# A change to a kernel

A Trainium2 kernel in raw Bass. Each change is traced through the code before it is run; then its result is given, and at the end why.

## The inputs

From the reference program:

~~~python
kernel_name = 'mk_adaln_attn_ffn_d1_seqx_r8_23c13e'
~~~

The reference program's inputs, by name, type and shape:

~~~text
x: float32 [32, 32, 256]
cond_2048: float32 [32, 256]
L0_cond_ada_w: float32 [256, 1536]
L0_cond_ada_b: float32 [1536]
L0_cond_qkv_w: float32 [256, 6144]
L0_cond_qkv_b: float32 [6144]
L0_cond_out_w: float32 [2048, 256]
L0_cond_out_b: float32 [256]
L0_cond_ffn_w1: float32 [256, 1024]
L0_cond_ffn_b1: float32 [1024]
L0_cond_ffn_w2: float32 [1024, 256]
L0_cond_ffn_b2: float32 [256]
L0_attn_Wz: float32 [256, 256]
L0_attn_bz: float32 [256]
L0_attn_Wn: float32 [256, 256]
L0_attn_bn: float32 [256]
L0_cond2_coupling: float32 [256, 256]
L0_cond2_bias: float32 [256]
L0_ffn_Wr: float32 [16, 256]
L0_ffn_br: float32 [16]
L0_ffn_W1: float32 [1024, 256]
L0_ffn_W2: float32 [256, 1024]
~~~

## The kernel

This version passes the check below. Parts that the changes do not touch are left out, as marked.

~~~python
from contextlib import ExitStack
import concourse.bass as bass
from concourse import mybir
ALU = mybir.AluOpType
ACT = mybir.ActivationFunctionType
F32 = mybir.dt.float32
F16 = mybir.dt.float16
BF16 = mybir.dt.bfloat16
I32 = mybir.dt.int32
ROOT_SEED = 0x5F3759DF
AX_X = mybir.AxisListType.X
P = 128
B, T, D = 32, 32, 256
N = B * T
KB = D // P
# ... lines 16 to 18 left out
HALF = N // 2
NH = N // HALF
# ... lines 21 to 23 left out
MB = MLP // P
NBLK, TOPK = 16, 4
# ... lines 26 to 28 left out
UNROLL = 4
STAGE_H = (0.5 * DT, 0.5 * DT, DT, DT / 6.0)
BIG = 3.0e38
# ... lines 32 to 50 left out
NBANK = 5
# ... lines 52 to 60 left out
def build(nc, xtok, xT, condT, ada_w, vecs, gate_b, out_b, gate_rows, br, wqk, wv, wo, ffn_w1, ffn_w2, wzT, wnT, coupT, wrT, w1T, w2T, out):
    with ExitStack() as ctx:
        def sb(name, shape, dt=F32):
            return ctx.enter_context(nc.sbuf_tensor(name, shape, dt))
        def sem(name):
            return ctx.enter_context(nc.semaphore(name))
        bank = [ctx.enter_context(nc.psum_tensor(f"bank{i}", [P, 512], F32)) for i in range(NBANK)]
        score = ctx.enter_context(nc.psum_tensor("score", [P, 2, 512], F32))
        spare = ctx.enter_context(nc.psum_tensor("spare", [P, 512], F32))
        x_sb = sb("x_sb", [P, KB, N])
# ... lines 71 to 79 left out
        wz_sb = sb("wz_sb", [P, KB, D])
        wn_sb = sb("wn_sb", [P, KB, D])
# ... lines 82 to 90 left out
        ada = sb("ada", [P, 6, KB, B])
        centred = sb("centred", [P, KB, HALF])
        square = sb("square", [P, KB, HALF])
        var = sb("var", [P, NH, HALF])
        rstd = sb("rstd", [P, NH, HALF])
# ... lines 96 to 101 stand in the diff
        v_sb = big[:, 4096:8192].bitcast(F16).rearrange("p (g c n) -> p g c n", g=G, c=2)
        adaw_sb = big[:, 4096:4096 + KB * 6 * D].rearrange("p (k n) -> p k n", k=KB)
        drive = sb("drive", [P, KB, N])
        drive_flat = drive[:].rearrange("p k n -> p (k n)")
        ao_sb = sb("ao_sb", [P, QUAD, N])
# ... lines 107 to 109 left out
        x3 = ao_sb[:, 2:4]
        gate_tok = drive_flat.rearrange("p (g n) -> p g n", n=D)
        gate_row = rstd[0:B, 0, 0:D]
        gate_bias = rstd[0:B, 0, D:2 * D]
        out_bias = rstd[:, 1, 0:D]
        xtok_of = (centred[:].rearrange("p k (g n) -> p (k g) n", n=D), square[:].rearrange("p k (g n) -> p (k g) n", n=D))
# ... lines 116 to 138 left out
        hb = sb("hb", [P, KB])
        b2_scaled = sb("b2_scaled", [P, KB])
        bn_neg = sb("bn_neg", [P, KB])
        bn_twice = sb("bn_twice", [P, KB])
        nn_ = sb("nn_", [P, HALF])
        tz = sb("tz", [P, HALF])
        tz_of = (tz[:], var[:, 0])
        nn_of = (nn_[:], var[:, 1])
        wscale = tz
        tn = sb("tn", [P, HALF])
        heads_of = (nn_[:], tn[:])
        nneg_of = (tn[:], square[:, 0])
        npos = sb("npos", [P, HALF])
        za = sb("za", [P, HALF])
        zb = square[:, 1]
        f1_pair = wqk_sb[:].rearrange("p j k w d -> p (j k w d)").bitcast(F16).rearrange("p (c n) -> p c n", c=2)
        f2_parts = (wv_sb[:].rearrange("p k n -> p (k n)").bitcast(F16), wo_sb[:].rearrange("p j n -> p (j n)").bitcast(F16))
        w1_pair = f2_sb[:].rearrange("p m n -> p (m n)").bitcast(F16).rearrange("p (c n) -> p c n", c=2)
        w2_pair = f1_sb[:].rearrange("p k n -> p (k n)").bitcast(F16).rearrange("p (c n) -> p c n", c=2)
        h_half = big[:, 0:MB * P].rearrange("p (a n) -> p a n", a=2)
        h_pair = big[:, MB * P:2 * MB * P].bitcast(F16).rearrange("p (c m n) -> p c m n", c=2, m=MB)
        hid_pair = big[:, :].bitcast(F16).rearrange("p (m c n) -> p m c n", m=MB, c=2)
        gelu_of = (npos[:], za[:])
        drive_pair = sb("drive_pair", [P, 2, T, KB * B], F16)
        c2_shifted = sb("c2_shifted", [P, KB])
        scaled_eye = sb("scaled_eye", [P, P], F16)
        qs = sb("qs", [P, 3, KB, B])
        ps = sb("ps", [P, KB * B])
        pscaled = sb("pscaled", [P, 5, KB * B])
        q_group = sb("q_group", [P, KB, UNROLL, B])
        q_flat = q_group[:].rearrange("p k t b -> p k (t b)")
        th16 = sb("th16", [P, KB * B], F16)
        th32 = sb("th32", [P, KB * B])
        thlo = sb("thlo", [P, KB * B], F16)
        sq = sb("sq", [P, KB * B])
        cub = sb("cub", [P, KB * B])
        base = sb("base", [P, KB * B])
        lin = sb("lin", [P, 3, KB * B])
        pacc = sb("pacc", [P, KB * B])
        qn = sb("qn", [P, KB, B])
# ... lines 179 to 212 left out
        full = [sem(f"full{i}") for i in range(NBANK)]
        free = [sem(f"free{i}") for i in range(NBANK)]
# ... lines 215 to 247 left out
        x3_ready = sem("x3_ready")
        gate_in = sem("gate_in")
        z_used = sem("z_used")
        drive_high = sem("drive_high")
# ... lines 252 to 257 stand in the diff
        q_high_ready = sem("q_high_ready")
        q_low_ready = sem("q_low_ready")
        q_clipped = sem("q_clipped")
        logits_done = sem("logits_done")
# ... lines 262 to 267 left out
        h_low_ready = sem("h_low_ready")
        out_full = sem("out_full")
        th16_ready = sem("th16_ready")
        th32_ready = sem("th32_ready")
# ... lines 272 to 276 left out
        AFTER = NQUAD * USES_PER_PASS
# ... lines 278 to 280 left out
        USE_GRU = [AFTER + 3 * KB + 2 * MB, AFTER + 6 * KB + 2 * MB]
# ... lines 282 to 289 left out
        def bank_of(use):
            return use % NBANK
        def count_of(use, start=0):
            return start * (USES_PER_PASS // NBANK) + use // NBANK + 1
# ... lines 294 to 310 left out
        class Own:
            def __init__(self, eng, semaphore):
                self.eng, self.sem, self.n, self.base = eng, semaphore, 0, 0
            def step(self, ins):
                ins.then_inc(self.sem, 1)
                self.n += 1
            def wait(self):
                self.eng.wait_ge(self.sem, self.base + self.n)
# ... lines 319 to 321 left out
        def _(sp):
# ... lines 323 to 334 left out
            sp.dma_start(x_sb[:], xT).then_inc(xT_loaded, 16)
            for dst, src in ((br_sb, br), (f1_sb, ffn_w1), (f2_sb, ffn_w2), (wz_sb, wzT), (wn_sb, wnT),
                             (coup_sb, coupT), (wr_sb, wrT), (w1_sb, w1T), (w2_sb, w2T)):
                sp.dma_start(dst[:], src).then_inc(late_loaded, 16)
# ... lines 339 to 392 left out
        def _(act):
# ... lines 394 to 429 left out
            for i in range(NQUAD):
                def high(use, dst, bias=None):
                    act.wait_ge(full[bank_of(use)], i * NPAR + count_of(use))
                    src = bank[bank_of(use)][:]
                    if bias is None:
                        ins = nc.scalar.activation(dst, src, ACT.Copy)
                    else:
                        ins = nc.scalar.activation(dst, src, ACT.Identity, bias=bias)
# ... lines 438 to 447 left out
                def exps(j):
                    act.wait_ge(shifted, i * QUAD + j + 1)
                    nc.scalar.activation(pe_[:], sc[:], ACT.Exp, scale=SCALE / WSCALE ** 2).then_inc(exp_ready, 1)
# ... lines 451 to 509 left out
            def empty(use, dst, func, bias=0.0, scale=1.0):
                act.wait_ge(full[bank_of(use)], count_of(use))
                nc.scalar.activation(dst, bank[bank_of(use)][:], func, bias=bias, scale=scale
                                     ).then_inc(free[bank_of(use)], 1)
            nc.scalar.activation(eps_log[:], eps[:], ACT.Sqrt)
            act.wait_ge(tok_var_ready, 1 + G // 2)
            nc.scalar.activation(tok_std[:, 0:G // 2], tok_mv[:, 0:G // 2, 1], ACT.Sqrt, bias=eps[:]).then_inc(tok_std_ready, 1)
            nc.scalar.activation(eps_gelu[:], eps[:], ACT.Gelu)
            def normalise_x2(h):
                act.wait_ge(tok_scale_ready, h + 1)
                for g in range(h * G // 2, (h + 1) * G // 2):
                    nc.scalar.activation(x2_norm[:, g], acc[:, g], ACT.Identity, bias=tok_shift[:, g:g + 1],
                                         scale=tok_rstd[:, g:g + 1]).then_inc(x2_normed, 1)
            def empty_x2(h):
                for k in range(KB):
                    use = USE_X2[h] + k
                    act.wait_ge(full[bank_of(use)], count_of(use))
                    nc.scalar.activation(x3[:, k, h * HALF:(h + 1) * HALF], bank[bank_of(use)][:], ACT.Copy
                                         ).then_inc(free[bank_of(use)], 1)
# ... lines 529 to 531 left out
            for h in range(NH):
                for m in range(MB):
# ... lines 534 to 536 left out
                    if n == MB:
                        x1_high(NH + 1)
# ... lines 539 to 541 left out
                    if n >= 2:
                        act.wait_ge(hid_low_ready, n - 1)
                    use = USE_F1[h] + m
                    empty(use, gelu_of[n % 2], ACT.Gelu, bias=v_("ffn_b1", m), scale=1.0 / WSCALE)
                    act.wait_ge(free[bank_of(use)], count_of(use) + 1)
# ... lines 547 to 576 stand in the diff
                nc.scalar.activation(pscaled[:, j], ps[:], ACT.Copy, scale=PSCALE[j]).then_inc(p_scaled, 1)
            def gelu(half):
                nc.scalar.activation(h_half[:, half], bank[half][:], ACT.Gelu, scale=1.0 / WSCALE).then_inc(h_ready, 1)
            def expand(half):
                blocks = slice(half * NBLK // 2, (half + 1) * NBLK // 2)
                nc.scalar.activation(dropx[:, half * MLP // 2:(half + 1) * MLP // 2].rearrange("p (c r) -> p c r", c=NBLK // 2),
                                     dropped[:, blocks].unsqueeze(2).broadcast_to([P, NBLK // 2, MLP // NBLK]), ACT.Copy
                                     ).then_inc(dropx_ready, 1)
            def high_half(half):
                nc.scalar.activation(h_pair[:, 0, 4 * half:4 * half + 4].rearrange("p m n -> p (m n)"), h_half[:, half],
                                     ACT.Copy).then_inc(h_high_ready, 1)
# ... lines 588 to 597 stand in the diff
                            scale_p(j)
                    if s == 1:
                        scale_p(4)
                    if n == 1:
                        act.wait_ge(q_clipped, i * UNROLL + 1)
# ... lines 603 to 606 left out
                    if n in GELU_AT:
                        half = GELU_AT.index(n)
                        act.wait_ge(hidden_full, i * 2 + half + 1)
                        gelu(half)
                    if n in HIGH_AT:
# ... lines 612 to 617 stand in the diff
            for half in range(2):
                expand(half)
            for half in range(2):
                act.wait_ge(hidden_full, 2 * (T // UNROLL) + half + 1)
                gelu(half)
                act.wait_ge(h_ready, 2 * (T // UNROLL) + half + 1)
                high_half(half)
        @block.tensor
        def _(pe):
            def mm(dst, lhsT, rhs, start, stop, **kw):
                return nc.tensor.matmul(dst, lhsT, rhs, start=start, stop=stop, **kw)
            def parts3(dst, a, b):
                return sum3(dst, ((a, b),))
            def sum3(dst, operands, start=True, stop=True):
                for n, (a, b) in enumerate(operands):
# ... lines 633 to 643 left out
            ada_chunks(spare, 0, 2 * KB).then_inc(ada_summed, 1)
# ... lines 645 to 656 left out
            ada_chunks(spare[:, D:], 3 * KB, 6 * KB).then_inc(ada2_summed, 1)
            with pe.Fori(0, NQUAD) as i:
                def fill(use):
                    pe.wait_ge(free[bank_of(use)], i * NPAR + count_of(use))
                    return bank[bank_of(use)]
                def taken(use):
                    pe.wait_ge(free[bank_of(use)], i * NPAR + count_of(use) + 1)
                def project(j):
                    pe.wait_ge(split_ready, i * NSPLIT + SPLIT_ORDER.index(("qk", j)) + 1)
                    weights = wqk_pair[:, j % 2].rearrange("p c (k w d) -> p c k w d", k=KB, w=2)
                    for h in range(NH):
                        pe.wait_ge(x1_ready, h + 1)
                        for w in range(2):
                            use = USE_PROJ[j] + h * 2 + w
                            dst = fill(use)
                            sum3(dst[:], [(weights[:, :, k, w], x1_pair[:, :, k, h * HALF:(h + 1) * HALF])
                                          for k in range(KB)]).then_inc(full[bank_of(use)], 1)
# ... lines 674 to 683 left out
                def values(*gs):
                    if gs[0] == 0:
                        pe.wait_ge(split_ready, i * NSPLIT + SPLIT_ORDER.index(("v", 1)) + 1)
                    for g in gs:
                        use = USE_V[g]
                        dst = fill(use)
                        sum3(dst[:], [(x1_pair[:, :, k, g * P:(g + 1) * P], wv_pair[:, :, k]) for k in range(KB)]
                             ).then_inc(full[bank_of(use)], 1)
                def mix(j):
# ... lines 693 to 696 left out
                    for h in range(NH):
                        use = USE_PV[j] + h
                        dst = fill(use)
# ... lines 700 to 702 left out
                        last.then_inc(full[bank_of(use)], 1)
                def out_project(pair, c, js):
                    use = USE_OUT[pair][c]
                    first, end = js[0] == 2 * pair, js[-1] == 2 * pair + 1
# ... lines 707 to 712 left out
                    dst = fill(use) if first else bank[bank_of(use)]
                    for g in (2 * c, 2 * c + 1):
                        for n, j in enumerate(js):
                            at, begin = dst[:, g % 2 * D:(g % 2 + 1) * D], first and n == 0 and g % 2 == 0
# ... lines 717 to 720 left out
                    if end:
                        last.then_inc(full[bank_of(use)], 1)
# ... lines 723 to 747 left out
            def fill(use):
                pe.wait_ge(free[bank_of(use)], count_of(use))
                return bank[bank_of(use)]
            def product(use, weights, rhs, nk):
                dst = fill(use)
                for k in range(nk):
                    last = mm(dst[:], weights(k), rhs(k), k == 0, k == nk - 1)
                last.then_inc(full[bank_of(use)], 1)
            def turn_x2(h):
                for k in range(KB):
                    dst = fill(USE_X2[h] + k)
# ... lines 759 to 761 left out
                    last.then_inc(full[bank_of(USE_X2[h] + k)], 1)
# ... lines 763 to 774 left out
            def hidden_layer(h):
                pe.wait_ge(x1_ready, NH + h + 1)
                if h == 0:
                    pe.wait_ge(mlp_split, 4)
                weights = f1_pair.rearrange("p c (k n) -> p c k n", k=KB)
                for m in range(MB):
                    dst = fill(USE_F1[h] + m)
                    sum3(dst[:], [(weights[:, :, k, m * P:(m + 1) * P], x1_pair[:, :, k, h * HALF:(h + 1) * HALF])
                                  for k in range(KB)]).then_inc(full[bank_of(USE_F1[h] + m)], 1)
            def output_layer(h):
                if h == 0:
                    pe.wait_ge(mlp_split, 8)
                dst = [fill(USE_F2[h] + ob) for ob in range(KB)]
                order = [(m, ob) for m in range(MB) for ob in range(KB)]
                if h == NH - 1:
                    order.sort(key=lambda pair: pair[1])
                for m, ob in order:
                    pe.wait_ge(hid_low_ready, h * MB + m + 1)
                    s = slice(m * D + ob * P, m * D + (ob + 1) * P)
                    hi, lo = (hid_pair[:, m, c, h * HALF:(h + 1) * HALF] for c in range(2))
                    mm(dst[ob][:], f2_parts[0][:, s], hi, m == 0, False)
                    mm(dst[ob][:], f2_parts[0][:, s], lo, False, False)
                    last = mm(dst[ob][:], f2_parts[1][:, s], hi, False, m == MB - 1)
                    if m == MB - 1:
                        last.then_inc(full[bank_of(USE_F2[h] + ob)], 1)
            def gates(h):
                pe.wait_ge(x3_ready, (h + 1) * KB)
                for ob in range(KB):
# ... lines 803 to 808 stand in the diff
            output_layer(0)
# ... lines 810 to 816 stand in the diff
                return mm(bank[m // 4][:, m % 4 * P:(m % 4 + 1) * P], w, (q_low if c == 1 else q_high)[:, k],
                          part % 24 == 0, False, skip_group_check=True)
            def drop(m):
                last = mm(bank[m // 4][:, m % 4 * P:(m % 4 + 1) * P], dropx[:, m * P:(m + 1) * P], ident[:], False, True,
                          skip_group_check=True)
                if m % 4 == 3:
                    last.then_inc(hidden_full, 1)
            def second_layer(part):
                m, ob, c = part // 6, part % 6 // 3, part % 3
                at = m * D + ob * P
                last = mm(bank[2 + ob][:, 0:P], w2_pair[:, c // 2, at:at + P], h_pair[:, c % 2, m],
                          m == 0 and c == 0, m == MB - 1 and c == 2, skip_group_check=True)
# ... lines 829 to 836 left out
            pe.wait_ge(drive_low, KB * NH)
            with pe.Fori(0, T // UNROLL) as i:
                for n in range(4 * UNROLL):
                    dst = score[:, n % 2]
                    for c in range(2):
                        mm(dst[:, 0:KB * B], scaled_eye[:],
                           drive_pair[:, c, bass.ds(i * UNROLL + n // 4, 1)].rearrange("p a n -> p (a n)"), c == 0, False,
                           skip_group_check=True)
                    pe.wait_ge(th16_ready, i * (4 * UNROLL) + n + 1)
                    for parts, src, ready in ((coup_parts, th16, None), (coup_parts[0:1], thlo, lo_ready)):
                        if ready is not None:
                            pe.wait_ge(ready, i * (4 * UNROLL) + n + 1)
# ... lines 849 to 854 left out
                    for what, part in FILL[n]:
                        if what == "logits":
                            if part == 0:
                                pe.wait_ge(q_clipped, i * UNROLL + 1)
# ... lines 859 to 867 left out
                        else:
                            m = part // 6
                            if part % 6 == 0 and m != 4:
                                pe.wait_ge(h_low_ready, i * MB + (m + 4 if n > 8 else m - 4))
                            second_layer(part)
                    if n == 4 * UNROLL - 1:
                        pe.wait_ge(h_low_ready, i * MB + MB)
# ... lines 875 to 878 left out
            for part in range(FILL[0][0][1], 6 * MB):
                if part % 6 == 0 and part >= 30:
                    pe.wait_ge(h_low_ready, last_iter * MB + part // 6 - 4)
# ... lines 882 to 890 left out
            for part in range(6 * MB):
                if part % 6 == 0:
                    pe.wait_ge(h_low_ready, last_iter * MB + part // 6 + 4)
                second_layer(part)
        @block.vector
        def _(dve):
            own = Own(dve, dve_step)
            V = nc.vector
            V.memset(sq[:, 0:1], 0.0).then_inc(free[NBANK - 1], 1)
            V.memset(eps[:], LN_EPS).then_inc(eps_ready, 1)
            own.step(V.memset(lg[:, NBLK:], BIG))
            def mod(c, k, h):
                nb = HALF // T
                return ada[:, c, k, h * nb:(h + 1) * nb].unsqueeze(2).broadcast_to([P, nb, T])
            def tok(ap):
                return ap.rearrange("p (b t) -> p b t", t=T)
# ... lines 907 to 909 left out
            for g in range(G):
                if g == 0:
                    own.wait()
                ins = V.bn_aggr(tok_mv[:, g], tok_stats[:, g])
# ... lines 914 to 1064 left out
            for i in range(NQUAD):
# ... lines 1066 to 1071 left out
                def low(use, hi, lo, bias=None):
                    pairs[0] += 1
                    dve.wait_ge(high_ready, i * PAIRS + pairs[0])
                    if bias is None:
                        ins = V.tensor_tensor(lo, bank[bank_of(use)][:], hi, ALU.subtract)
                    else:
                        ins = V.scalar_tensor_tensor(lo, bank[bank_of(use)][:], bias, hi, ALU.add, ALU.subtract)
# ... lines 1079 to 1117 left out
                def add_heads(pair, c):
                    use = USE_OUT[pair][c]
                    a = pair_of(c)
                    dve.wait_ge(full[bank_of(use)], i * NPAR + count_of(use))
                    V.tensor_tensor(a, bank[bank_of(use)][:], a, ALU.add).then_inc(free[bank_of(use)], 1)
# ... lines 1123 to 1186 left out
            def hidden_lows(h):
                for m in range(MB):
# ... lines 1189 to 1195 left out
                    hi, lo = (hid_pair[:, m, c, h * HALF:(h + 1) * HALF] for c in range(2))
                    dve.wait_ge(hid_high_ready, n + 1)
                    V.tensor_tensor(lo, gelu_of[n % 2], hi, ALU.subtract).then_inc(hid_low_ready, 1)
                if h == 0:
                    x1_low(1)
            def wait_full(use):
                dve.wait_ge(full[bank_of(use)], count_of(use))
            def residual(h):
                s = slice(h * HALF, (h + 1) * HALF)
                for ob in range(KB):
                    use = USE_F2[h] + ob
                    wait_full(use)
                    tmp = centred[:, ob]
                    dve.wait_ge(free[bank_of(USE_X2[h] + ob)], count_of(USE_X2[h] + ob) + 1)
                    V.scalar_tensor_tensor(tok(tmp), tok(bank[bank_of(use)][:]), b2_scaled[:, ob:ob + 1], mod(GATE2, ob, h),
# ... lines 1211 to 1251 stand in the diff
            hidden_lows(0)
            dve.wait_ge(late_loaded, 9 * 16)
            own.step(V.tensor_scalar(coup_rest[:], coup_sb[:], CSCALE, None, ALU.mult))
            own.wait()
            own.step(V.tensor_copy(coup_parts[0][:], coup_rest[:]))
            own.wait()
            own.step(V.tensor_tensor(coup_parts[1][:], coup_rest[:], coup_parts[0][:], ALU.subtract))
            own.wait()
            V.tensor_scalar(bn_neg[:], v_("bn"), -1.0, None, ALU.mult).then_inc(coup_ready, 1)
            V.tensor_scalar(bn_twice[:], v_("bn"), 2.0, None, ALU.mult).then_inc(coup_ready, 1)
            V.tensor_scalar(hb[:], v_("bz"), 0.5, None, ALU.mult).then_inc(coup_ready, 1)
            mlp_lows(8, 9, 10, 11)
# ... lines 1264 to 1274 stand in the diff
                return ap.rearrange("p (k b) -> p k b", k=KB)
            def mark(ins):
                own.step(ins)
                return own.n
            def low(t, s):
                dve.wait_ge(th32_ready, 4 * t + s + 1)
                V.tensor_tensor(thlo[:], th32[:], th16[:], ALU.subtract).then_inc(lo_ready, 1)
            def stage(t, s, own_q, q, linear, ready, second=None, third=None, late=False):
                squared = mark(V.tensor_tensor(kb(sq[:]), q, q, ALU.mult))
                if second:
                    second()
                if late:
                    low(t, s)
                dve.wait_ge(dve_step, squared)
                cubed = mark(stt(kb(cub[:]), kb(sq[:]), -3.0 - 3.0 * own_q / STAGE_H[s], q, ALU.add, ALU.mult))
# ... lines 1290 to 1300 left out
                stt(qs[:, s] if s < 3 else qn[:], kb(score[:, s % 2, 0:KB * B]), STAGE_H[s] / CSCALE, kb(base[:]),
                    ALU.mult, ALU.add).then_inc(q_ready, 1)
            def top_k(n, step):
                if step == 0:
                    dve.wait_ge(logits_done, n + 1)
                    ins = V.tensor_tensor(lg[:, 0:NBLK], spare[:, 0:NBLK], br_sb[:], ALU.add)
                else:
                    dve.wait_ge(topk_step, 3 * n + step)
                    if step == 1:
                        ins = V.max(top8[:], lg[:])
                    elif step == 2:
                        ins = V.match_replace(lgr[:], top8[:], lg[:], -BIG)
                    else:
                        V.tensor_scalar(dropped[:], lgr[:, 0:NBLK], -BIG, DROP, ALU.not_equal, ALU.mult
# ... lines 1315 to 1321 stand in the diff
                a, b = (0, P) if part is None else (part * P // 2, (part + 1) * P // 2)
                ins = V.tensor_tensor(h_pair[:, 1, m, a:b], h_half[:, m // 4, m % 4 * P + a:m % 4 * P + b],
                                      h_pair[:, 0, m, a:b], ALU.subtract)
                if part != 0:
                    ins.then_inc(h_low_ready, 1)
            def put_out(g, ob):
                if ob == 0:
                    dve.wait_ge(out_full, g + 3)
                V.scalar_tensor_tensor(osb[:, ob, g * P:(g + 1) * P].rearrange("p (t b) -> p t b", b=B),
                                       bank[2 + ob][:, 0:P].rearrange("p (t b) -> p t b", b=B), 1.0 / WSCALE,
                                       drive[:, ob].rearrange("p (b t) -> p t b", t=T)[:, g * UNROLL:(g + 1) * UNROLL],
                                       ALU.mult, ALU.add).then_inc(out_ready, 1)
            def group_work(n, at, slot):
                if at == 4:
# ... lines 1336 to 1349 left out
            def clip_q(t):
                dve.wait_ge(q_ready, 4 * t + 1)
                if t % UNROLL == 1:
                    dve.wait_ge(logits_done, t // UNROLL + 1)
                    dve.wait_ge(q_low_ready, KB * (t // UNROLL + 1))
                V.tensor_scalar(q_group[:, :, (t - 1) % UNROLL], qn[:], CLAMP, -CLAMP, ALU.min, ALU.max
                                ).then_inc(q_clipped, 1)
            def split_q(n, k):
                dve.wait_ge(q_high_ready, n + 1)
                V.tensor_tensor(q_low[:, k], q_flat[:, k], q_high[:, k], ALU.subtract).then_inc(q_low_ready, 1)
            summed = None
            for t in range(T):
# ... lines 1362 to 1365 left out
                def line(n, q, row, j=None):
                    src = kb(pscaled[:, j] if j is not None else lin[:, n])
# ... lines 1368 to 1371 left out
                    lined[n] = mark(stt(kb(lin[:, n]), q, row, src, ALU.mult, ALU.add))
                def add_p(q, row):
                    if added[0] is None:
                        scaled(4)
                        src = pscaled[:, 4]
                    else:
                        dve.wait_ge(dve_step, added[0])
                        src = pacc[:]
                    added[0] = mark(stt(kb(pacc[:]), q, row, kb(src), ALU.mult, ALU.add))
                if t:
                    dve.wait_ge(dve_step, summed)
                    summed = mark(stt(kb(pacc[:]), q3, ROWS[4][4], kb(pacc[:]), ALU.mult, ALU.add))
                clip_q(t)
                if t:
                    dve.wait_ge(dve_step, summed)
# ... lines 1387 to 1393 stand in the diff
                      second=lambda: line(1, q0, 1.0 - H2 * ROWS[2][1], 2),
                      third=lambda: line(2, q0, -1.0 / 3.0 - H6 * ROWS[3][1], 3))
                line(1, q1, -H2 * ROWS[2][2])
                dve.wait_ge(q_ready, 4 * t + 3)
                stage(t, 2, 0.0, q2, lin[:, 1], lambda: dve.wait_ge(dve_step, lined[1]),
                      second=lambda: line(2, q1, 1.0 / 3.0 - H6 * ROWS[3][2]),
                      third=lambda: line(2, q2, 2.0 / 3.0 - H6 * ROWS[3][3]))
                add_p(q0, ROWS[4][1])
                dve.wait_ge(q_ready, 4 * t + 4)
                stage(t, 3, 1.0 / 3.0, q3, lin[:, 2], lambda: dve.wait_ge(dve_step, lined[2]),
                      second=lambda: add_p(q1, ROWS[4][2]),
                      third=lambda: add_p(q2, ROWS[4][3]))
                summed = added[0]
            n = T // UNROLL
# ... lines 1408 to 1462 left out
~~~

## The check

Each version is built for the chip and then run in the instruction-level simulator with its race detector on. The run must end, and the outputs must be finite and agree with the reference within bounds. A version can fail by a data race, a semaphore race, a deadlock, NaN or inf, wrong values, a read of memory that it has not written, or a refusal by the build. The simulator fills memory that was never written with NaN and refuses most reads of bytes that still belong to an earlier tile. The race detector takes semaphore waits and drains, with what follows from them, as order. Queue order serves between TensorE's matmuls and transposes, except in the row-tile case below; on another engine it does not order a compute instruction's write after an earlier compute instruction's read, whatever the distance. It also counts as data races, when nothing orders them, two engines on one PSUM bank and 32-partition quadrant, reads included; two matmuls from different row tiles of one tiling mode into one bank and quadrant; and two Pool instructions in which different Q7 cores both read or both write the same 16 partitions, the cores being counted from each operand's start partition. A wait on an engine's compute instruction covers its earlier compute instructions. Most reads of SBUF or PSUM bytes last written under another tensor's name are refused, padding included.

## Change 1, to the kernel above

~~~diff
--- before.py
+++ after.py
@@ -96,6 +96,7 @@
         eps = sb("eps", [P, 1])
         eps_log = sb("eps_log", [P, 1])
         eps_gelu = sb("eps_gelu", [P, 1])
+        one_half = sb("one_half", [P, 1])
         x1 = sb("x1", [P, KB, N])
         big = sb("big", [P, 2 * 4096])
         qk_sb = big[:, 0:4096].bitcast(F16).rearrange("p (r w c n) -> p r w c n", r=2, w=2, c=2)
@@ -252,6 +253,9 @@
         drive_low = sem("drive_low")
         eye_ready = sem("eye_ready")
         tn_ready = sem("tn_ready")
+        half_full = sem("half_full")
+        half_ready = sem("half_ready")
+        za_ready = sem("za_ready")
         q_ready = sem("q_ready")
         clip_ready = sem("clip_ready")
         p_scaled = sem("p_scaled")
@@ -547,30 +551,56 @@
                     nc.scalar.activation(hid_pair[:, m, 0, h * HALF:(h + 1) * HALF], gelu_of[n % 2], ACT.Copy
                                          ).then_inc(hid_high_ready, 1)
             act.wait_ge(coup_ready, 3)
-            def drive_bias(n):
+            def drive_bias(n, used, times=slice(0, T)):
                 h, ob = n // KB, n % KB
                 nb = B // NH
-                act.wait_ge(z_used, n + 1)
-                nc.scalar.activation(drive_pair[:, 0, :, ob * B + h * nb:ob * B + (h + 1) * nb],
-                                     drive[:, ob, h * HALF:(h + 1) * HALF].rearrange("p (b t) -> p t b", t=T),
+                act.wait_ge(z_used, used)
+                nc.scalar.activation(drive_pair[:, 0, times, ob * B + h * nb:ob * B + (h + 1) * nb],
+                                     drive[:, ob, h * HALF:(h + 1) * HALF].rearrange("p (b t) -> p t b", t=T)[:, times],
                                      ACT.Identity, bias=c2_shifted[:, ob:ob + 1]).then_inc(drive_high, 1)
-            n = 0
-            for h in range(NH):
-                for ob in range(KB):
-                    use = USE_GRU[h] + 2 * ob
-                    if n >= 2:
-                        act.wait_ge(z_used, n - 1)
-                    act.wait_ge(full[bank_of(use)], count_of(use))
-                    nc.scalar.activation(nneg_of[n % 2], bank[bank_of(use)][:], ACT.Relu, bias=bn_neg[:, ob:ob + 1], scale=-1.0
-                                         ).then_inc(gate_in, 1)
-                    empty(use, nn_of[n % 2], ACT.Relu, bias=bn_twice[:, ob:ob + 1], scale=2.0)
-                    act.wait_ge(gate_in, n + 1)
-                    nc.scalar.activation(nneg_of[n % 2], nneg_of[n % 2], ACT.Tanh, scale=-0.5).then_inc(tn_ready, 1)
-                    empty(use + 1, tz_of[n % 2], ACT.Tanh, bias=hb[:, ob:ob + 1], scale=0.5)
-                    if n:
-                        drive_bias(n - 1)
-                    n += 1
-            drive_bias(n - 1)
+            def relu_pair(n, piece, cols, ob, ready):
+                src = bank[bank_of(USE_GRU[n // KB] + 2 * ob)]
+                nc.scalar.activation(nneg_of[n % 2][:, cols], src[:, cols], ACT.Relu, bias=bn_neg[:, ob:ob + 1], scale=-1.0
+                                     ).then_inc(gate_in, 1)
+                nc.scalar.activation(nn_of[n % 2][:, cols], src[:, cols], ACT.Relu, bias=bn_twice[:, ob:ob + 1], scale=2.0
+                                     ).then_inc(ready, 1)
+                act.wait_ge(gate_in, piece + 1)
+                nc.scalar.activation(nneg_of[n % 2][:, cols], nneg_of[n % 2][:, cols], ACT.Tanh, scale=-0.5
+                                     ).then_inc(tn_ready, 1)
+            def gate_tanh(n, cols, ob, ready):
+                nc.scalar.activation(tz_of[n % 2][:, cols], bank[bank_of(USE_GRU[n // KB] + 2 * ob + 1)][:, cols], ACT.Tanh,
+                                     bias=hb[:, ob:ob + 1], scale=0.5).then_inc(ready, 1)
+            def wait_product(use):
+                act.wait_ge(full[bank_of(use)], count_of(use))
+            every, first_half, second_half = slice(0, HALF), slice(0, HALF // 2), slice(HALF // 2, HALF)
+            for ob in range(KB):
+                use = USE_GRU[0] + 2 * ob
+                wait_product(use)
+                relu_pair(ob, ob, every, ob, free[bank_of(use)])
+                wait_product(use + 1)
+                gate_tanh(ob, every, ob, free[bank_of(use + 1)])
+            drive_bias(0, 1)
+            drive_bias(1, 2)
+            use = USE_GRU[1]
+            act.wait_ge(half_full, 1)
+            relu_pair(2, 2, first_half, 0, half_ready)
+            wait_product(use + 1)
+            gate_tanh(2, first_half, 0, half_ready)
+            wait_product(use)
+            relu_pair(2, 3, second_half, 0, free[bank_of(use)])
+            gate_tanh(2, second_half, 0, free[bank_of(use + 1)])
+            wait_product(use + 2)
+            relu_pair(3, 4, every, 1, free[bank_of(use + 2)])
+            wait_product(use + 3)
+            gate_tanh(3, every, 1, free[bank_of(use + 3)])
+            act.wait_ge(free[bank_of(use + 3)], count_of(use + 3) + 1)
+            nc.scalar.activation(za[:], tz_of[1], ACT.Identity, bias=one_half[:], scale=-0.5).then_inc(za_ready, 1)
+            drive_bias(2, 4)
+            act.wait_ge(q_ready, 1)
+            nc.scalar.activation(th16[:], qn[:].rearrange("p k b -> p (k b)"), ACT.Tanh).then_inc(th16_ready, 1)
+            nc.scalar.activation(th32[:], qn[:].rearrange("p k b -> p (k b)"), ACT.Tanh).then_inc(th32_ready, 1)
+            drive_bias(3, 5, slice(0, UNROLL))
+            drive_bias(3, 5, slice(UNROLL, T))
             ROWS = recovery_rows()
             PSCALE = [-h * row[0] for h, row in zip(STAGE_H, ROWS)] + [ROWS[4][0]]
             def scale_p(j):
@@ -588,10 +618,6 @@
             with act.Fori(0, T // UNROLL) as i:
                 for u, s in ((u, s) for u in range(UNROLL) for s in range(4)):
                     n = 4 * u + s
-                    act.wait_ge(q_ready, i * (4 * UNROLL) + n + 1)
-                    src = (qs[:, s - 1] if s else qn[:]).rearrange("p k b -> p (k b)")
-                    nc.scalar.activation(th16[:], src, ACT.Tanh).then_inc(th16_ready, 1)
-                    nc.scalar.activation(th32[:], src, ACT.Tanh).then_inc(th32_ready, 1)
                     if s == 0:
                         act.wait_ge(p_ready, i * UNROLL + u + 1)
                         for j in range(4):
@@ -612,6 +638,10 @@
                         half = HIGH_AT.index(n)
                         act.wait_ge(h_ready, i * 2 + half + 1)
                         high_half(half)
+                    act.wait_ge(q_ready, i * (4 * UNROLL) + n + 2)
+                    src = (qs[:, s] if s < 3 else qn[:]).rearrange("p k b -> p (k b)")
+                    nc.scalar.activation(th16[:], src, ACT.Tanh).then_inc(th16_ready, 1)
+                    nc.scalar.activation(th32[:], src, ACT.Tanh).then_inc(th32_ready, 1)
             act.wait_ge(q_clipped, T + 1)
             nc.scalar.activation(q_high[:], q_flat, ACT.Copy).then_inc(q_high_ready, 1)
             act.wait_ge(dropped_ready, T // UNROLL + 1)
@@ -803,6 +833,20 @@
                     for w, weights in enumerate((wn_sb, wz_sb)):
                         product(USE_GRU[h] + 2 * ob + w, lambda k: weights[:, k, ob * P:(ob + 1) * P],
                                 lambda k: x3[:, k, h * HALF:(h + 1) * HALF], KB)
+            def last_gates():
+                dst = [fill(USE_GRU[1] + w) for w in range(2)]
+                pe.wait_ge(x3_ready, KB + 1)
+                for w, weights in enumerate((wn_sb, wz_sb)):
+                    mm(dst[w][:], weights[:, 0, 0:P], x3[:, 0, HALF:N], True, False, skip_group_check=True)
+                pe.wait_ge(x3_ready, 2 * KB)
+                mm(dst[0][:, 0:HALF // 2], wn_sb[:, 1, 0:P], x3[:, 1, HALF:HALF + HALF // 2], False, False,
+                   skip_group_check=True).then_inc(half_full, 1)
+                mm(dst[1][:], wz_sb[:, 1, 0:P], x3[:, 1, HALF:N], False, True, skip_group_check=True
+                   ).then_inc(full[bank_of(USE_GRU[1] + 1)], 1)
+                mm(dst[0][:, HALF // 2:HALF], wn_sb[:, 1, 0:P], x3[:, 1, HALF + HALF // 2:N], False, True,
+                   skip_group_check=True).then_inc(full[bank_of(USE_GRU[1])], 1)
+                for w, weights in enumerate((wn_sb, wz_sb)):
+                    product(USE_GRU[1] + 2 + w, lambda k: weights[:, k, P:2 * P], lambda k: x3[:, k, HALF:N], KB)
             hidden_layer(0)
             turn_normed(1)
             turn_x2(1)
@@ -810,7 +854,7 @@
             hidden_layer(1)
             gates(0)
             output_layer(1)
-            gates(1)
+            last_gates()
             def hidden(part):
                 m, k, c = part // 6, part % 6 // 3, part % 3
                 w = w1_pair[:, c // 2, k * MLP + m * P:k * MLP + (m + 1) * P]
@@ -1211,41 +1255,43 @@
                                            ALU.add, ALU.mult).then_inc(free[bank_of(use)], 1)
                     dve.wait_ge(free[bank_of(use)], count_of(use) + 1)
                     V.tensor_tensor(x3[:, ob, s], x3[:, ob, s], tmp, ALU.add).then_inc(x3_ready, 1)
-            def min_gru(h):
-                s = slice(h * HALF, (h + 1) * HALF)
-                for ob in range(KB):
-                    n = h * KB + ob
-                    use = USE_GRU[h] + 2 * ob
-                    twice, four = npos[:], zb
-                    dve.wait_ge(tn_ready, n + 1)
-                    dve.wait_ge(free[bank_of(use)], count_of(use) + 1)
-                    own.step(V.scalar_tensor_tensor(twice, nneg_of[n % 2], 1.0, nn_of[n % 2], ALU.add, ALU.add))
-                    dve.wait_ge(free[bank_of(use + 1)], count_of(use + 1) + 1)
-                    own.step(V.tensor_scalar(za[:], tz_of[n % 2], -0.5, 0.5, ALU.mult, ALU.add))
-                    own.wait()
-                    own.step(V.scalar_tensor_tensor(four, tz_of[n % 2], 1.0, twice, ALU.add, ALU.mult))
-                    own.wait()
-                    a0, b0 = tok(za[:])[:, :, 0:1], tok(zb)[:, :, 0:1]
-                    own.step(V.scalar_tensor_tensor(b0, a0, 2.0, b0, ALU.mult, ALU.add))
-                    own.wait()
-                    own.step(V.memset(a0, 0.0))
-                    own.wait()
-                    own.step(V.tensor_tensor_scan(npos[:], za[:], four, 0.0, ALU.mult, ALU.add))
-                    own.wait()
-                    V.scalar_tensor_tensor(drive[:, ob, s], npos[:], 0.25, x_sb[:, ob, s], ALU.mult, ALU.add
-                                           ).then_inc(z_used, 1)
-                    dve.wait_ge(z_used, n + 1)
-                    if n:
-                        drive_lows(n - 1)
-            def drive_lows(n):
+            def min_gru(n, piece, cols, nn_in, tz_in, za_in=None):
+                h, ob = n // KB, n % KB
+                at = slice(h * HALF + cols.start, h * HALF + cols.stop)
+                twice, four = npos[:, cols], zb[:, cols]
+                dve.wait_ge(tn_ready, piece + 1)
+                dve.wait_ge(*nn_in)
+                own.step(V.scalar_tensor_tensor(twice, nneg_of[n % 2][:, cols], 1.0, nn_of[n % 2][:, cols], ALU.add, ALU.add))
+                dve.wait_ge(*tz_in)
+                if za_in is None:
+                    own.step(V.tensor_scalar(za[:, cols], tz_of[n % 2][:, cols], -0.5, 0.5, ALU.mult, ALU.add))
+                own.wait()
+                own.step(V.scalar_tensor_tensor(four, tz_of[n % 2][:, cols], 1.0, twice, ALU.add, ALU.mult))
+                if za_in is not None:
+                    dve.wait_ge(*za_in)
+                own.wait()
+                a0, b0 = tok(za[:, cols])[:, :, 0:1], tok(four)[:, :, 0:1]
+                own.step(V.scalar_tensor_tensor(b0, a0, 2.0, b0, ALU.mult, ALU.add))
+                own.wait()
+                own.step(V.memset(a0, 0.0))
+                own.wait()
+                own.step(V.tensor_tensor_scan(twice, za[:, cols], four, 0.0, ALU.mult, ALU.add))
+                own.wait()
+                V.scalar_tensor_tensor(drive[:, ob, at], twice, 0.25, x_sb[:, ob, at], ALU.mult, ALU.add
+                                       ).then_inc(z_used, 1)
+            def emptied(use):
+                return free[bank_of(use)], count_of(use) + 1
+            def drive_lows(n, highs, times=slice(0, T), done=drive_low):
                 h, ob = n // KB, n % KB
                 at = slice(ob * B + h * (B // NH), ob * B + (h + 1) * (B // NH))
-                dve.wait_ge(drive_high, n + 1)
-                V.scalar_tensor_tensor(drive_pair[:, 1, :, at],
-                                       drive[:, ob, h * HALF:(h + 1) * HALF].rearrange("p (b t) -> p t b", t=T),
-                                       c2_shifted[:, ob:ob + 1], drive_pair[:, 0, :, at], ALU.add, ALU.subtract
-                                       ).then_inc(drive_low, 1)
+                dve.wait_ge(drive_high, highs)
+                ins = V.scalar_tensor_tensor(drive_pair[:, 1, times, at],
+                                             drive[:, ob, h * HALF:(h + 1) * HALF].rearrange("p (b t) -> p t b", t=T)[:, times],
+                                             c2_shifted[:, ob:ob + 1], drive_pair[:, 0, times, at], ALU.add, ALU.subtract)
+                if done is not None:
+                    ins.then_inc(done, 1)
             own.step(V.memset(q_group[:], 0.0))
+            own.step(V.memset(one_half[:], 0.5))
             V.tensor_scalar(ps[:], cond_sb[:].rearrange("p k b -> p (k b)"), PSHIFT, None, ALU.subtract).then_inc(p_ready, 1)
             own.step(V.tensor_scalar(c2_shifted[:], v_("c2_b"), PSHIFT, None, ALU.subtract))
             own.wait()
@@ -1264,11 +1310,25 @@
             residual(0)
             hidden_lows(1)
             dve.wait_ge(hid_low_ready, NH * MB)
-            min_gru(0)
+            every, first_half, second_half = slice(0, HALF), slice(0, HALF // 2), slice(HALF // 2, HALF)
+            for n in range(KB):
+                use = USE_GRU[0] + 2 * n
+                min_gru(n, n, every, emptied(use), emptied(use + 1))
+                dve.wait_ge(z_used, n + 1)
+            drive_lows(0, 1)
+            drive_lows(1, 2)
             residual(1)
             V.tensor_copy(qn[:], cond_sb[:]).then_inc(q_ready, 1)
-            min_gru(1)
+            use = USE_GRU[1]
+            min_gru(2, 2, first_half, (half_ready, 1), (half_ready, 2))
+            dve.wait_ge(z_used, 3)
+            min_gru(2, 3, second_half, emptied(use), emptied(use + 1))
+            dve.wait_ge(z_used, 4)
+            min_gru(3, 4, every, emptied(use + 2), emptied(use + 3), (za_ready, 1))
+            drive_lows(2, 3, slice(0, UNROLL))
+            drive_lows(3, 4, slice(0, UNROLL))
             H1, H2, H6 = STAGE_H[0], STAGE_H[2], STAGE_H[3]
+            LATER = (T - UNROLL) // 4
             ROWS = recovery_rows()
             stt = V.scalar_tensor_tensor
             def kb(ap):
@@ -1315,7 +1375,15 @@
                                         ).then_inc(dropped_ready, 1)
                         return
                 ins.then_inc(topk_step, 1)
+            def later_drive(piece, part):
+                first, width = UNROLL + piece % 4 * LATER, LATER
+                times = {None: slice(first, first + width), 0: slice(first, first + width // 2),
+                         1: slice(first + width // 2, first + width)}[part]
+                drive_lows(2 + piece // 4, 3 if piece < 4 else 5, times, None if part == 0 else h_low_ready)
             def split_h(n, m, part=None):
+                if n == 0:
+                    later_drive(m - 5 if m >= 5 else m + 3, part)
+                    return
                 count = MB * n + (m + 4 if m < 5 else m - 4)
                 if part != 1 and count > 3:
                     dve.wait_ge(h_high_ready, 2 * ((count - 4) // MB) + (count - 4) % MB // 4 + 1)
@@ -1387,7 +1455,7 @@
                     V.tensor_scalar(ps[:], pacc[:], CLAMP - PSHIFT, -CLAMP - PSHIFT, ALU.min, ALU.max).then_inc(p_ready, 1)
                 dve.wait_ge(q_clipped, t + 1)
                 stage(t, 0, 1.0, q0, pscaled[:, 0], lambda: scaled(0),
-                      second=None if t else lambda: drive_lows(KB * NH - 1), late=True)
+                      late=True)
                 line(0, q0, 1.0 - H1 * ROWS[1][1], 1)
                 dve.wait_ge(q_ready, 4 * t + 2)
                 stage(t, 1, 0.0, q1, lin[:, 0], lambda: dve.wait_ge(dve_step, lined[0]),
~~~

### Trace

1. Hunks in order.
 - `one_half`, [P,1] SBUF, is added.
 - Semaphores `half_full`, `half_ready` and `za_ready` are added.
 - ACT gate code: the loop over four units becomes units 0 and 1 whole, unit 2 in two column halves (256 each) and unit 3 whole. ACT now writes `za`, `th16`/`th32` for slot 0 move ahead of the loop, and `drive_bias` takes a count and a time slice.
 - ACT loop: the `q_ready` wait and the two Tanh move to the slot end, with count n + 2.
 - PE: `last_gates` replaces `gates(1)`, with 256-column matmuls in the bank of `USE_GRU[1]`.
 - DVE: `min_gru` takes pieces, `drive_lows` takes slices, and `one_half` is set.
 - DVE: `later_drive` replaces `split_h` for n == 0, and `drive_lows` leaves stage 0.

2. Bank numbers. KB = 2, and MB = 8 is taken from the 4-block banks and two halves. `USE_GRU` = [AFTER+22, AFTER+28]. Uses 28, 29, 30 and 31 fall in four different banks, because `bank_of` is modulo 5. Their previous users are 23, 24, 25 and 26. Uses 23 to 25 are gate products of h = 0, emptied by ACT. The owner of use 26 is not printed, but it lies before the last gates, and `residual(1)` must be done anyway for `x3_ready` to reach 4.

3. `one_half`: is it written before ACT reads it? DVE runs `own.step(V.memset(one_half[:], 0.5))` ahead of the `coup_ready` increments, and ACT waits `act.wait_ge(coup_ready, 3)` before the gate code. A wait on an engine's compute instruction covers its earlier compute instructions. The operand is a [P,1] bias, which ACTIVATE takes.

4. `drive_high` and `z_used` counts. `z_used` becomes 1 and 2 (units 0, 1), 3 and 4 (halves of unit 2), then 5 (unit 3). `drive_bias(2, 4)` and `drive_bias(3, 5, ...)` match this. `drive_high` reaches 1, 2, 3, 4 (times 0:4 of unit 3) and 5. `drive_lows(2, 3, ...)` and `drive_lows(3, 4, ...)` match. `drive_low` gets four increments, which meets PE's `KB * NH` = 4, and PE then has times 0..3 of all units.

5. Later times: LATER = 28/4 = 7, so the pieces start at 4, 11, 18 and 25 and end at 32. Calls m = 5, 6, 7, 0, ..., 4 give pieces 0..7. A split piece increments only on part 1, as before. PE waits for `h_low_ready` of 8 at slot 15 of iteration 0, before iteration 1 reads times 4..7. The counts agree.

6. With n = 0, is `h_pair` low read unwritten? It lies in `big`, whose bytes `hid_pair` filled with finite fp16 values. `put_out` first waits `out_full` for g + 3, so the groups using these values are discarded. The lost `h_high_ready` wait leaves PE's read of `h_pair[:, 0]` ordered by other waits, such as `th16_ready` of a slot past the HIGH_AT one. HIGH_AT and FILL are left out, so this stays undecided.

7. Rotated Tanh: slot 0 is issued before the loop with `q_ready` 1, given by DVE before `min_gru(2)`. The last trip waits 7*16 + 15 + 2 = 129, and DVE gives 1 + 128 = 129. There is no deadlock. `th16` is overwritten only after the DVE step that consumed the previous score.

8. Buffers of two slots: unit 2 reuses `tn`, `nn_` and `tz` of unit 0, and unit 3 those of unit 1. `drive_bias(1, 2)` waited for `z_used` 2, after DVE had read both. This is ordered.

9. PSUM in `last_gates`: can ACT read the bank while PE writes it? PE issues `mm(dst[0][:, 0:HALF // 2], ...).then_inc(half_full, 1)`, then the `dst[1]` product, then `mm(dst[0][:, HALF // 2:HALF], ...)`. ACT does `act.wait_ge(half_full, 1)` and `relu_pair(2, 2, first_half, 0, half_ready)`, whose two activations read columns 0..255 of that same `bank[bank_of(use)]`.
 Between the first `dst[0]` half and the second, PE waits for nothing. `half_ready` is awaited only by DVE. ACT awaits `full` of `use` only after these reads. So the read of columns 0..255 and the write of columns 256..511 are unordered on one bank, in all four quadrants. The PSUM page of the Trainium skill says a TensorE write and a ScalarE read in one bank and quadrant collide even at disjoint columns. The check counts that as a data race. It does not depend on column overlap.

10. Bank of use 29: the second matmul into `dst[1]` covers all 512 columns and signals `full`. ACT reads it after `wait_product(use + 1)`, and PE does not write it again. No conflict there.

11. `za` now has two writers. ACT writes all 512 columns: `nc.scalar.activation(za[:], tz_of[1], ...)`. Its last wait on `z_used` was for 2. After that it waits for `half_full`, `gate_in`, `full` of uses 28 to 31, and its own `free` increment of use 31. PE's waits behind those reach DVE only as far as `x3_ready` 4, from `residual(1)`.
 DVE's `min_gru(2, 2, first_half, ...)` and `min_gru(2, 3, second_half, ...)` come after `residual(1)`. Each writes `za[:, cols]`, clears `a0`, and scans `za[:, cols]`. ACT's `z_used` wait for 4 stands in `drive_bias(2, 4)`, one line after the `za` write. DVE waits `za_ready` only in `min_gru(3, ...)`. Neither side orders the other, so this is a second data race. If ACT gets there early, unit 2 would also be scanned with unit 3's coefficients.

12. Unit 3 itself: DVE waits `za_ready` before clearing `a0`, and `four` is formed from `tz_of[1]`, which ACT's `za` activation only reads. That part is sound.

13. Ranking: the bank race of step 9 is met first, as PE runs straight into the second half with no wait. The `za` race of step 11 follows. Both lack any ordering edge on every schedule. No build refusal and no hang shows in the printed lines. The expected result is a data race.

Verdict before the run: it fails with a data race (chance of passing: 3 in 100).

### Result

The version failed with a data race.

~~~text
PsumBankConflict: PSUM bank conflict (core 0): Activation READ(bank3) and the earlier PE WRITE(bank3) both use PSUM bank 3, partitions 0-31, and nothing orders them: the earlier instruction is PE instruction #2003 and engine Activation is only synchronized with PE instructions through #2001.
Prior Instruction I-2104 :  PE Matmult out=[dt.float32@bank3_set+256:[[512, 128], [1, 256]]] in=[dt.float32@ao_sb_set+3840:[[4096, 128], [1, 256]], dt.float32@wn_sb_set+256:[[512, 128], [1, 128]]] start_tensor_calc=False stop_tensor_calc=True tile_size=(128, 128) tile_position=(0, 0)  update:S[full3]++1
Current Instruction I-974 : ACT Activation wait:S[half_full]>=1 out=[dt.float32@tn_set:[[512, 128], [1, 256]]] in=[dt.float32@bank3_set:[[512, 128], [1, 256]], dt.float32@bn_neg_set:[[2, 128], [1, 1]], -1, 0] func=ActivationFunctionType.Relu  update:S[gate_in]++1
~~~

## Trying a fix

Step 9 found this: PE #2003 (I-2104) writes columns 256..511 of bank3 while ACT I-974, released by `half_full` at #2001, reads columns 0..255. PE must await `half_ready` 1 first. Step 11's `za` race is mended too, by awaiting `z_used` 4.

~~~diff
--- before.py
+++ after.py
@@ -595,4 +595,5 @@
             gate_tanh(3, every, 1, free[bank_of(use + 3)])
             act.wait_ge(free[bank_of(use + 3)], count_of(use + 3) + 1)
+            act.wait_ge(z_used, 4)
             nc.scalar.activation(za[:], tz_of[1], ACT.Identity, bias=one_half[:], scale=-0.5).then_inc(za_ready, 1)
             drive_bias(2, 4)
@@ -844,4 +845,5 @@
                 mm(dst[1][:], wz_sb[:, 1, 0:P], x3[:, 1, HALF:N], False, True, skip_group_check=True
                    ).then_inc(full[bank_of(USE_GRU[1] + 1)], 1)
+                pe.wait_ge(half_ready, 1)
                 mm(dst[0][:, HALF // 2:HALF], wn_sb[:, 1, 0:P], x3[:, 1, HALF + HALF // 2:N], False, True,
                    skip_group_check=True).then_inc(full[bank_of(USE_GRU[1])], 1)
~~~

`half_ready` 1 comes from the second Relu, so it covers both bank reads; its later increment follows on ACT. The full-width `dst[1]` product precedes the new PE wait, so ACT can proceed. `z_used` 4 follows unit 2's last scan and precedes DVE's `za_ready` wait, so no cycle forms. The remaining risk is a hidden fault in the later drive pieces or the left-out loop lines. Chance of passing: 83 in 100.

The patched version passed the check.

The run confirms that both added waits leave no race that the check reports and no deadlock; the patched version was not run on a chip. The patch cures the bank fault. The `za` wait was not tested alone, so only the printed waits support it. PE's second half of `dst[0]` no longer overlaps ACT's first-half reads of that bank, nor the `za` activation DVE's unit 2. Moving `drive_bias(2, 4)` ahead of that activation would supply the same `z_used` order.

## Why change 1 failed

The deciding rule is a TensorE write and a ScalarE read in one PSUM bank and quadrant without order. It comes from the check, and the PSUM page of the Trainium skill agrees.

Before the change, `product` signalled `full` on its last matmul, after which ACT read, and within the gate code DVE alone wrote `za`.

A chip can be harmed: the page gives `PSUM_COLLISION`, status 1004 and mostly wrong data for the reader whenever the two accesses overlap, disjoint columns included.

The trace in hindsight. The forecast of a data race was right, and step 9 decided it.

The recounts hold: `q_ready` ends at 1 + 4*32 = 129, and `drive_low` at 4.

Step 11 names a second race, on `za`. Its opening, that `za` now has two writers, is false for the kernel as a whole: ACT already wrote `za` in the hidden layer, through `gelu_of = (npos[:], za[:])`. What is new is ACT's write within the gate code, and the race stands. No run reported it, because the first run stopped at the bank race and the patched version mends both. The printed waits support it.

Step 6 stayed open because HIGH_AT and FILL are left out. The patched version leaves that code alone and passes, so the check has no objection to it. Step 2 left the owner of use 26 open, and step 5 took the call order from left-out lines.

To carry over. When a change signals a consumer after part of a PSUM bank is finished, list every later matmul into that bank up to the producer's next wait that covers the consumer's read. Disjoint columns do not separate a ScalarE read from a TensorE write in the same bank and quadrant.
